# A change to a kernel

A Trainium2 kernel in raw Bass. Each change is traced through the code before it is run; then its result is given, and at the end why.

## The inputs

From the reference program:

~~~python
kernel_name = 'mk_decoder_postln_d1_seqx_r4_9ea57d'
~~~

The reference program's inputs, by name, type and shape:

~~~text
x: float32 [8, 256, 512]
ctx_2048: float32 [8, 256, 512]
mask_BxS2_ik0: int32 [8, 256]
L0_attn_W_Q: float32 [16, 512, 128]
L0_attn_W_K: float32 [16, 512, 128]
L0_attn_W_V: float32 [16, 512, 128]
L0_attn_W_O: float32 [16, 128, 512]
L0_attn_b_Q: float32 [16, 128]
L0_attn_b_K: float32 [16, 128]
L0_attn_b_V: float32 [16, 128]
L0_attn_b_O: float32 [512]
L0_xattn_Wq: float32 [512, 512]
L0_xattn_bq: float32 [512]
L0_xattn_Wk: float32 [512, 512]
L0_xattn_bk: float32 [512]
L0_xattn_Wv: float32 [512, 512]
L0_xattn_bv: float32 [512]
L0_xattn_Wo: float32 [512, 512]
L0_xattn_bo: float32 [512]
L0_xattn_ln_gamma: float32 [512]
L0_xattn_ln_beta: float32 [512]
L0_xattn_residual_scale: float32 []
L0_ffn_w1: float32 [2048, 512]
L0_ffn_b1: float32 [2048]
L0_ffn_gamma: float32 [2048]
L0_ffn_beta: float32 [2048]
L0_ffn_w2: float32 [512, 2048]
L0_ffn_b2: float32 [512]
~~~

## The kernel

This version passes the check below. Parts that the changes do not touch are left out, as marked.

~~~python
from contextlib import ExitStack
import concourse.bass as bass
from concourse import mybir
F32 = mybir.dt.float32
F32R = mybir.dt.float32r
BF16 = mybir.dt.bfloat16
I32 = mybir.dt.int32
ALU = mybir.AluOpType
ACT = mybir.ActivationFunctionType
AX_X = mybir.AxisListType.X
P = 128
def decoder_layer(nc, T, out):
    B, S, D = T["x"].shape
# ... lines 14 to 17 left out
    CH = D // P
# ... lines 19 to 23 left out
    XD = D // XH
# ... lines 25 to 30 left out
    with ctx:
        def sem(name):
            return ctx.enter_context(nc.semaphore(name))
        def keep(name, shape, dt=F32):
            return ctx.enter_context(nc.sbuf_tensor(name, shape, dt))
        acc = keep("acc", [P, TILES, D])
        ident = keep("ident", [P, P])
        bank = [ctx.enter_context(nc.psum_tensor(f"bank{i}", [P, 512], F32)) for i in range(8)]
# ... lines 39 to 74 left out
def wait(eng, sem, value):
    if isinstance(value, int) and value <= 0:
        return
    eng.wait_ge(sem, value)
def self_attention(nc, T, env, keep):
    (acc, ident, bank, const_in, acc_in, o_added, UNITS, CH, D, W, S, LW, PAIRS, GROUPS, TILES,
     SELF_SCALE) = (env[n] for n in (
         "acc ident bank const_in acc_in o_added UNITS CH D W S LW PAIRS GROUPS TILES SELF_SCALE").split())
# ... lines 83 to 89 left out
    with ExitStack() as ctx:
        def sem(name):
            return keep.enter_context(nc.semaphore(name))
        def sb(name, shape, dt=F32):
            return ctx.enter_context(nc.sbuf_tensor(name, shape, dt))
# ... lines 95 to 118 left out
        inv = sb("inv", [P, 2, 2])
# ... lines 120 to 147 left out
        def live(t, lag):
            return not isinstance(t, int) or 0 <= t - lag < UNITS
# ... lines 150 to 167 left out
        def sync(sp):
            xT = T["xT"]
            for w in range(PAIRS):
                sp.dma_start(acc[:, 4 * w:4 * w + 4, :], xT[:, :, w * W:(w + 1) * W]).then_inc(xT_in[w], 16)
                if w == 0:
                    for n in range(STG):
                        sp.dma_start(stage[:, n, :], T["w_self"][0, n]).then_inc(stage_in[n], 16)
                    for dst, src in ((qk_bias, T["qk_bias"]), (cos, T["cos"]), (sin, T["sin"]),
                                     (tri, T["tri"]), (ident, T["ident"])):
# ... lines 177 to 187 left out
        def tensor(pe):
            def three(ps, pairs):
                last = None
                for n, (ah, al, bh, bl) in enumerate(pairs):
                    pe.matmul(ps, ah, bh, start=n == 0, stop=False)
                    pe.matmul(ps, ah, bl, start=False, stop=False)
                    last = pe.matmul(ps, al, bh, start=False, stop=n == len(pairs) - 1)
                return last
            def project(t, k, which):
                h, w = k % 2, k // 2
                piece = (QP, KP)[which][h]
                if k < 2:
                    wait(pe, w_ready, (t - h) + (piece + 1))
                if which == 0 and h == 0:
                    wait(pe, x_split, 4 * (w + 1))
                wait(pe, qk_turned, (t - 1) * 2 + which + 1)
                three((psQ, psK)[which][:, :],
                      [(w_hi[:, piece, c * P:(c + 1) * P], w_lo[:, piece, c * P:(c + 1) * P],
                        x_hi[:, c, w * W:(w + 1) * W], x_lo[:, c, w * W:(w + 1) * W]) for c in range(CH)]
                      ).then_inc(qk_proj, 1)
            def project_v(t, k):
                h, w = k % 2, k // 2
                if k == 0:
                    wait(pe, w_ready, t + (V1 + 1))
                wait(pe, v_ready, t)
                for j in range(2):
                    tok = slice((4 * w + 2 * h + j) * P, (4 * w + 2 * h + j + 1) * P)
                    wv = [(w_hi[:, V0 + c // 2, (c % 2) * 256:(c % 2 + 1) * 256],
                           w_lo[:, V0 + c // 2, (c % 2) * 256:(c % 2 + 1) * 256]) for c in range(CH)]
                    last = three(psV[:, j * 256:(j + 1) * 256],
                                 [(x_hi[:, c, tok], x_lo[:, c, tok], wv[c][0], wv[c][1]) for c in range(CH)])
                last.then_inc(v_proj, 1)
# ... lines 220 to 228 left out
            def turn(u, b):
                pe.wait_ge(p_normed, u * 2 + b + 1)
                wait(pe, pT_ready, u * 2 + b)
                for n in range(3):
                    last = pe.transpose(psT[:, n * P:(n + 1) * P], p[:, b, n * P:(n + 1) * P], ident[:])
                last.then_inc(turned, 1)
            def mix(u, k, b):
# ... lines 236 to 243 left out
                last = pe.matmul(psZ[:, o + P:o + S], v[:, w % 2, 2 * b + 1, h * P:(h + 1) * P],
                                 pT[:, b, S:LW], start=False, stop=True)
                if b == 1:
                    last.then_inc(z_mm, 1)
            def output(t, k, j):
# ... lines 249 to 254 left out
                tok = slice((first + j) * P, (first + j + 1) * P)
# ... lines 256 to 259 left out
            def emit(t, k, i):
# ... lines 261 to 266 left out
                if live(t, 0):
                    project(t, k, 0)
# ... lines 269 to 272 left out
                if live(t, 0):
                    project(t, k, 1)
# ... lines 275 to 281 left out
                if live(t, 0):
                    project_v(t, k)
# ... lines 284 to 286 left out
        def vector(dve):
            for n in range(TILES):
                w, c = n // CH, n % CH
                dve.wait_ge(x_rounded, n + 1)
                tok = slice(w * W, (w + 1) * W)
                nc.vector.tensor_tensor(x_lo[:, c, tok], acc[:, n, :], x_hi[:, c, tok].bitcast(F32),
                                        ALU.subtract).then_inc(x_split, 1)
# ... lines 294 to 305 left out
            def rope(t, k, which, g2):
# ... lines 307 to 310 left out
                for o, i, tab, dst in ((slice(0, P), slice(0, P), cos, rope_a),
                                       (slice(0, 64), slice(64, P), sin, rope_b),
                                       (slice(64, P), slice(0, 64), sin, rope_b)):
                    n = i.stop - i.start
                    last = nc.vector.scalar_tensor_tensor(
                        dst[o, which, :].rearrange("p (b s) -> p b s", b=2),
                        ps[i, :].rearrange("p (b s) -> p b s", b=2), bias[i],
                        tab[i, :].unsqueeze(1).broadcast_to([n, 2, S]), ALU.add, ALU.mult)
                last.then_inc(qk_turned, 1)
# ... lines 320 to 323 left out
            def invert(u, b):
                dve.wait_ge(total_ready, u * 2 + b + 1)
                nc.vector.tensor_scalar(total_e[:, b, :], total[:, b, :], 1e-6, None, ALU.add
# ... lines 327 to 329 left out
                nc.vector.reciprocal(inv[:, b, :], total_e[:, b, :]).then_inc(inv_ready, 1)
            def v_out(u, k, vb):
# ... lines 332 to 334 left out
                nc.vector.tensor_tensor(v[:, w % 2, 2 * h:2 * h + 2, :],
                                        psV[:, :].rearrange("p (j n) -> p j n", j=2),
                                        vb.unsqueeze(1).broadcast_to([P, 2, 256]), ALU.add
                                        ).then_inc(v_ready, 1)
            def z_low(u, k):
# ... lines 340 to 343 left out
                nc.vector.tensor_tensor(z_lo[:, w % 2, h, :], psZ[:, :], z_hi[:, w % 2, h, :].bitcast(F32),
                                        ALU.subtract).then_inc(z_ready, 1)
            def add_output(t, k, j):
# ... lines 347 to 352 left out
                nc.vector.tensor_tensor(tile, psO[:, :], tile, ALU.add).then_inc(o_added, 1)
            def emit(t, k, i):
# ... lines 355 to 360 left out
                if live(t, 1):
                    v_out(t - 1, (k - 1) % 8, v_bias[:, bass.ds(group(t, k, i, 1) * 256, 256)])
# ... lines 363 to 381 left out
        def scalar(act):
            for n in range(TILES):
# ... lines 384 to 386 left out
                nc.scalar.copy(x_hi[:, c, w * W:(w + 1) * W], acc[:, n, :]).then_inc(x_rounded, 1)
# ... lines 388 to 393 left out
            def exps(u, b):
                act.wait_ge(max_ready, u * 2 + b + 1)
                act.wait_ge(abs_ready, u * 2 + b + 1)
                nc.scalar.activation(e[:, b, 0:P], e[:, b, 0:P], ACT.Exp, bias=neg_max[:, b, 0:1])
                nc.scalar.activation(e[:, b, P:LW], e[:, b, P:LW], ACT.Exp, bias=neg_max[:, b, 1:2]
                                     ).then_inc(e_ready, 1)
# ... lines 400 to 405 left out
            def take_turned(u, b):
                act.wait_ge(turned, u * 2 + b + 1)
                wait(act, z_mm, u)
                nc.scalar.copy(pT[:, b, :], psT[:, 0:LW]).then_inc(pT_ready, 1)
            def z_high(u, k):
# ... lines 411 to 414 left out
                nc.scalar.copy(z_hi[:, w % 2, h, :], psZ[:, :]).then_inc(zh_ready, 1)
            def round_piece(g, n):
                act.wait_ge(stage_in[n % STG], g * (PIECES // STG * 16) + (n // STG + 1) * 16)
                nc.scalar.copy(w_hi[:, n, :], stage[:, n % STG, :]).then_inc(w_rounded, 1)
# ... lines 419 to 436 left out
            def emit(t, k, i):
# ... lines 438 to 445 left out
                if live(t, 1):
                    exps(t - 1, 0)
                    abs_and_sign(t - 1, 1)
                    exps(t - 1, 1)
# ... lines 450 to 455 left out
        def gpsimd(pool):
            def split_low(n, g_done):
                pool.wait_ge(w_rounded, g_done + (n + 1))
                nc.gpsimd.tensor_tensor(w_lo[:, n, :], stage[:, n % STG, :], w_hi[:, n, :].bitcast(F32),
                                        ALU.subtract).then_inc(w_ready, 1)
            def add_rope(t, k, which):
                pool.wait_ge(qk_turned, t * 2 + which + 1)
                wait(pool, scores, (t - 2) * 2 + 2)
                nc.gpsimd.tensor_tensor(qk[:, k % 2, which, :], rope_a[:, which, :], rope_b[:, which, :],
                                        ALU.add).then_inc(qk_ready, 1)
            def norm(u, b):
                pool.wait_ge(inv_ready, u * 2 + b + 1)
                for rows, cols in ((0, slice(0, P)), (1, slice(P, LW))):
                    n = cols.stop - cols.start
                    last = nc.gpsimd.tensor_tensor(p[:, b, cols], p[:, b, cols],
                                                   inv[:, b, rows:rows + 1].broadcast_to([P, n]), ALU.mult)
                last.then_inc(p_normed, 1)
# ... lines 473 to 495 left out
def cross_attention(nc, T, env, keep):
    (acc, ident, bank, o_added, x2_ready, B, CH, D, S, TILES, CROSS_SCALE, LN_EPS, UNITS) = (env[n] for n in (
        "acc ident bank o_added x2_ready B CH D S TILES CROSS_SCALE LN_EPS UNITS").split())
    K_, V_, Q_, O_ = 0, 4, 8, 12
    PIECES, STG = 16, 4
    HEADS_IN = 4
    H = P // HEADS_IN
    ATTEND_DONE = TILES * 8
    psS, psA, psP, psO = bank[0:4], bank[4], (bank[5], bank[6]), bank[7]
    LIMIT = 50.0
    v_proj = env["shared_sems"]["v_proj"]
    with ExitStack() as ctx:
        def sem(name):
            return keep.enter_context(nc.semaphore(name))
        def sb(name, shape, dt=F32):
            return ctx.enter_context(nc.sbuf_tensor(name, shape, dt))
        w_hi = sb("xw_hi", [P, PIECES, 512], F32R)
        w_lo = sb("xw_lo", [P, PIECES, 512], F32R)
        stage = sb("xstage", [P, STG, 512])
        c_raw = sb("c_raw", [P, CH, S])
        x1 = sb("x1", [P, 2, D])
# ... lines 517 to 523 stand in the diff
        x_lo = sb("x1_lo", [P, CH, S], F32R)
        o_hi = sb("o_hi", [P, 2, CH, S], F32R)
# ... lines 526 to 533 stand in the diff
        gamma = sb("gamma", [P, D])
        beta = sb("beta", [P, D])
        q_bias = sb("xq_bias", [P, CH])
        q_bias_s = sb("q_bias_s", [P, CH])
        k_bias = sb("xk_bias", [P, CH])
        mask_i = sb("mask_i", [P, TILES], I32)
        mask = sb("mask", [P, TILES, 2])
# ... lines 541 to 562 left out
        kq_out = sem("kq_out")
        v_out = sem("v_out")
        t_rounded = sem("t_rounded")
        t_out = sem("t_out")
        s_mm = sem("s_mm")
        clipped = sem("clipped")
        e_ready = sem("xe_ready")
# ... lines 570 to 575 stand in the diff
        y_out = sem("y_out")
        biased = sem("biased")
        guarded = [sem(f"guarded{i}") for i in range(3)]
        rooted = [sem(f"rooted{i}") for i in range(3)]
        stat_done = [sem(f"stat_done{i}") for i in range(3)]
        aggr_done = [sem(f"aggr_done{i}") for i in range(3)]
# ... lines 582 to 597 left out
        def live(b, back=0):
            return not isinstance(b, int) or 0 <= b - back < B
        def before(b, i):
            return (b, i - 1) if i else (b - 1, CH - 1)
        def sync(sp):
# ... lines 603 to 612 left out
            for dst, src in ((b_o, "b_o"), (vb, "xv_bias"), (ob, "xo_bias"), (gamma, "ln_gamma"),
# ... lines 614 to 624 left out
        def tensor(pe):
            def three(ps, pairs):
                for n, (ah, al, bh, bl) in enumerate(pairs):
                    pe.matmul(ps, ah, bh, start=n == 0, stop=False)
                    pe.matmul(ps, ah, bl, start=False, stop=False)
                    last = pe.matmul(ps, al, bh, start=False, stop=n == len(pairs) - 1)
                return last
# ... lines 632 to 634 left out
            def project_k(b, o):
                if b is not None and isinstance(b, int) and b == 0:
                    pe.wait_ge(w_ready, K_ + o + 1)
                if o == 0:
                    pe.wait_ge(c_ready, b + 1)
                if o == 0:
                    wait(pe, kq_out, b * 8 - 1)
                elif o == 1:
                    wait(pe, kq_out, b * 8)
                elif o == 2:
                    pe.wait_ge(kq_out, b * 8 + 2)
                else:
                    pe.wait_ge(v_out, b * 2 + 1)
                ps = psP[(0, 1, 1, 0)[o]]
                feature_chunk(ps, K_, o, c_hi, c_lo).then_inc(kq_mm, 1)
            def project_v(b, j):
                if isinstance(b, int) and b == 0:
                    pe.wait_ge(w_ready, V_ + 4)
                pe.wait_ge(kq_out, b * 8 + (1, 3)[j])
                tok = slice(j * P, (j + 1) * P)
                three(psP[j][:, :], [(c_hi[:, c, tok], c_lo[:, c, tok], w_hi[:, V_ + c, :], w_lo[:, V_ + c, :])
                                     for c in range(CH)]).then_inc(v_mm, 1)
            def turn_x(b, j):
                pe.wait_ge(x1_ready, b * 2 + j + 1)
                if j == 0:
                    pe.wait_ge(kq_out, b * 8 + 4)
                else:
                    pe.wait_ge(v_out, b * 2 + 2)
                for c in range(CH):
                    last = pe.transpose(psP[j][:, c * P:(c + 1) * P],
                                        x1[:, j, c * P:(c + 1) * P], ident[:])
                last.then_inc(t_mm, 1)
            def project_q(b, o):
                if isinstance(b, int) and b == 0:
                    pe.wait_ge(w_ready, Q_ + o + 1)
                if o == 0:
                    pe.wait_ge(t_out, b * 2 + 2)
# ... lines 672 to 681 stand in the diff
                wait(pe, clipped, (b * CH + c) * HEADS_IN)
                for kt in range(2):
                    for h in range(HEADS_IN):
                        rows = slice(h * H, (h + 1) * H)
                        last = pe.matmul(psS[h][:, kt * S:(kt + 1) * S], kT[rows, par, c, kt * P:(kt + 1) * P],
                                         qT[rows, par, c, :], start=True, stop=True)
                last.then_inc(s_mm, 1)
            def mix(b, par, c):
# ... lines 690 to 705 stand in the diff
                if j == 0:
                    pe.wait_ge(o_ready, b * CH + CH)
                wait(pe, y_out, b * 2 + j)
                tok = slice(j * P, (j + 1) * P)
                three(psO[:, :], [(o_hi[:, par, c, tok], o_lo[:, par, c, tok], w_hi[:, O_ + c, :], w_lo[:, O_ + c, :])
                                  for c in range(CH)]).then_inc(o_mm, 1)
            pe.wait_ge(o_added, ATTEND_DONE)
            def emit(b, par):
                for i in range(CH):
                    if live(b):
                        score(b, par, i)
                    pb, pc = before(b, i)
                    if live(pb):
                        mix(pb, par if i else 1 - par, pc)
# ... lines 720 to 733 stand in the diff
            dve.wait_ge(consts, 2)
            nc.vector.tensor_scalar(mask[:, :, 1], mask[:, :, 0], -1.0, LIMIT, ALU.add, ALU.mult).then_inc(consts, 1)
            nc.vector.tensor_tensor(rs2[:], rs[:], rs[:], ALU.mult).then_inc(consts, 1)
            nc.vector.tensor_scalar(q_bias_s[:], q_bias[:], CROSS_SCALE, None, ALU.mult).then_inc(consts, 1)
            def take_mask(b, par):
                nc.vector.tensor_copy(mask_now[:, par, :, :], mask[:, bass.ds(b * 2, 2), :]).then_inc(mask_ready, 1)
            def clip(b, c):
                dve.wait_ge(s_mm, b * CH + c + 1)
                for h in range(HEADS_IN):
                    nc.vector.tensor_scalar(e[:, c % 2, h, :], psS[h][:, :], LIMIT, -LIMIT, ALU.min, ALU.max
                                            ).then_inc(clipped, 1)
            def norm(b, c):
# ... lines 746 to 759 stand in the diff
                nc.vector.tensor_tensor(x_lo[:, :, tok], psP[j][:, :].rearrange("p (c t) -> p c t", c=CH),
                                        x_hi[:, :, tok].bitcast(F32), ALU.subtract).then_inc(t_out, 1)
            def statistics(n, b, j, src, first_free):
                i = b * 2 + j
                if first_free is not None:
                    wait(dve, *first_free)
# ... lines 766 to 769 left out
            def guard_variance(n, b):
                dve.wait_ge(aggr_done[n], b * 2 + 2)
                wait(dve, rooted[n], b)
                if n == 1:
                    nc.vector.tensor_scalar(guard[:, n, :], mv[:, n, :, 1], rs2[:], LN_EPS, ALU.mult, ALU.add
                                            ).then_inc(guarded[n], 1)
                else:
                    nc.vector.tensor_scalar(guard[:, n, :], mv[:, n, :, 1], LN_EPS, None, ALU.add
# ... lines 778 to 783 left out
            def x1_norm(b):
                dve.wait_ge(rooted[0], b + 1)
                wait(dve, x1_kept, b * 2)
                for j in range(2):
                    nc.vector.tensor_scalar(x1[:, j, :], acc[:, tile_at(b, j), :], mv[:, 0, j, 0:1],
                                            rstd[:, 0, j:j + 1], ALU.subtract, ALU.mult).then_inc(x1_ready, 1)
            def take_y(b, par, j):
                dve.wait_ge(o_mm, b * 2 + j + 1)
                wait(dve, summed, (b - 1) * 2)
                nc.vector.tensor_tensor(y[:, par, j, :], psO[:, :], ob[:], ALU.add).then_inc(y_out, 1)
# ... lines 794 to 797 left out
            def scale_y(b, par):
# ... lines 799 to 802 left out
                for j in range(2):
                    nc.vector.tensor_scalar(y[:, par, j, :], y[:, par, j, :], mv[:, 1, j, 0:1], rstd_s[:, j:j + 1],
                                            ALU.subtract, ALU.mult).then_inc(z_done, 1)
# ... lines 806 to 810 left out
            def x2_norm(b):
                dve.wait_ge(rooted[2], b + 1)
                for j in range(2):
                    nc.vector.tensor_scalar(acc[:, tile_at(b, j), :], acc[:, tile_at(b, j), :], mv[:, 2, j, 0:1],
                                            rstd[:, 2, j:j + 1], ALU.subtract, ALU.mult).then_inc(x2_ready, 1)
            def emit(b, par):
                for i in range(CH):
                    if live(b):
                        clip(b, i)
                    if i == 3 and live(b + 1):
                        take_mask(b + 1, 1 - par)
                    pb, pc = before(b, i)
                    if live(pb):
                        norm(pb, pc)
# ... lines 825 to 830 stand in the diff
                    if i == 1:
                        if live(b, 1):
                            take_y(b - 1, 1 - par, 0)
                        if live(b + 1):
                            take_v(b + 1, 1 - par, 1)
                            x1_norm(b + 1)
# ... lines 837 to 847 left out
        def scalar(act):
            def round_piece(n):
                act.wait_ge(stage_in[n % STG], (n // STG + 1) * 16)
                nc.scalar.copy(w_hi[:, n, :], stage[:, n % STG, :]).then_inc(w_rounded, 1)
            def round_c(b):
# ... lines 853 to 855 left out
                nc.scalar.copy(c_hi[:], c_raw[:]).then_inc(c_rounded, 1)
# ... lines 857 to 864 left out
            def take_k(b, par, o):
                act.wait_ge(kq_mm, b * 8 + o + 1)
                nc.scalar.activation(kT[:, par, o, :], psP[(0, 1, 1, 0)[o]][:, 0:S], ACT.Identity,
                                     bias=k_bias[:, o:o + 1]).then_inc(kq_out, 1)
            def take_q(b, par, o):
                act.wait_ge(kq_mm, b * 8 + 4 + o + 1)
                nc.scalar.activation(qT[:, par, o, :], psP[o % 2][:, 0:S], ACT.Identity, scale=CROSS_SCALE,
                                     bias=q_bias_s[:, o:o + 1]).then_inc(kq_out, 1)
            def round_x(b, j):
                act.wait_ge(t_mm, b * 2 + j + 1)
                tok = slice(j * P, (j + 1) * P)
                nc.scalar.copy(x_hi[:, :, tok], psP[j][:, :].rearrange("p (c t) -> p c t", c=CH)
                               ).then_inc(t_rounded, 1)
            def keep_x(b, j):
                act.wait_ge(x1_ready, b * 2 + j + 1)
                nc.scalar.copy(acc[:, tile_at(b, j), :], x1[:, j, :]).then_inc(x1_kept, 1)
            def exps(b, par, c, heads):
                n = b * CH + c
                if c == 0 and heads[0] == 0:
                    act.wait_ge(mask_ready, b + 1)
                for h in heads:
                    act.wait_ge(clipped, n * HEADS_IN + h + 1)
                    for kt in range(2):
                        part = e[:, c % 2, h, kt * S:(kt + 1) * S]
                        last = nc.scalar.activation(part, part, ACT.Exp, scale=mask_now[:, par, kt, 0:1],
# ... lines 890 to 906 stand in the diff
                            take_k(nb, npar, 2 * i)
                            take_k(nb, npar, 2 * i + 1)
                        elif i == 2:
                            round_x(nb, 0)
                            round_x(nb, 1)
                            keep_x(nb, 0)
# ... lines 913 to 920 left out
            bodies(act, emit)
        def gpsimd(pool):
            def split_low(n):
                pool.wait_ge(w_rounded, n + 1)
                nc.gpsimd.tensor_tensor(w_lo[:, n, :], stage[:, n % STG, :], w_hi[:, n, :].bitcast(F32),
                                        ALU.subtract).then_inc(w_ready, 1)
# ... lines 927 to 936 stand in the diff
                    nc.gpsimd.tensor_tensor(tile, tile, b_o[:], ALU.add).then_inc(biased, 1)
            def root(n, b, free):
                pool.wait_ge(guarded[n], b + 1)
                wait(pool, *free)
                nc.gpsimd.tensor_tensor(rstd[:, n, :], guard[:, n, :], m_half[:], ALU.pow).then_inc(rooted[n], 1)
            def finish_y(b, par):
                for j in range(2):
# ... lines 944 to 947 left out
                    nc.gpsimd.tensor_tensor(tile, tile, beta[:], ALU.add).then_inc(betaed, 1)
                    pool.wait_ge(x1_kept, b * 2 + j + 1)
                    pool.wait_ge(betaed, b * 2 + j + 1)
                    nc.gpsimd.tensor_tensor(acc[:, tile_at(b, j), :], acc[:, tile_at(b, j), :], tile, ALU.add
# ... lines 952 to 955 left out
            split_c(0)
            for n in range(STG, 2 * STG):
                split_low(n)
            pool.wait_ge(small_in, SMALL)
            add_bias(0)
            for n in range(2 * STG, PIECES):
# ... lines 962 to 970 stand in the diff
                        root(0, b + 1, (x1_ready, (b + 1) * 2))
                    if i == 2:
                        if live(b + 2):
                            if not (isinstance(b, int) and b + 2 == 0):
                                add_bias(b + 2)
                        if live(b, 1):
# ... lines 977 to 985 left out
def feed_forward(nc, T, out, env, keep):
    (acc, ident, bank, x2_ready, out_done, CH, D, F, FCH, TILES, LN_EPS, ROUND) = (env[n] for n in (
        "acc ident bank x2_ready out_done CH D F FCH TILES LN_EPS ROUND").split())
# ... lines 989 to 991 left out
    with ExitStack() as ctx:
        def sem(name):
            return keep.enter_context(nc.semaphore(name))
        def sb(name, shape, dt=F32):
            return ctx.enter_context(nc.sbuf_tensor(name, shape, dt))
        w_raw = [sb("w1_raw", [P, CH, F]), sb("w2_raw", [P, FCH, D])]
        w1 = sb("w1", [P, CH, F], BF16)
        w2 = sb("w2", [P, FCH, D], BF16)
# ... lines 1000 to 1002 left out
        b2 = sb("b2", [P, D])
        ident_b = sb("ident_b", [P, P], BF16)
        ones = sb("fones", [P, P])
# ... lines 1006 to 1008 left out
        xt = sb("xt", [P, D])
        xq = sb("xq", [P, D], BF16)
        xT = sb("xT", [P, CH, P], BF16)
        yb = sb("yb", [P, 2, D])
# ... lines 1013 to 1031 left out
        names = ("fsmall_in w_totals w_summed w_folded w_meant w_meaned w_inverted w_shifted w_cut "
                 "w_quantised fconsts xa_max xa_guard xa_inv xa_scale x_shifted xq_ready x_turned xT_ready f1 h_ready "
                 "gelu_ready h_stat h_aggr h_guarded h_rooted h_centred h_normed h_scaled h_shiftup ha_max "
                 "ha_guard ha_inv ha_scale h_shifted hq_ready h_turned hT_ready f2 y_ready y_summed y_stat y_aggr "
# ... lines 1036 to 1047 left out
        def live(t, lag=0):
            return not isinstance(t, int) or 0 <= t - lag < TILES
# ... lines 1050 to 1065 left out
        def tensor(pe):
            pe.wait_ge(s["w_folded"], 2)
            pe.matmul(psO[:, 0:2], ones[:], w_sum[:], start=True, stop=True).then_inc(s["w_meant"], 1)
            def turn_x(t):
                pe.wait_ge(s["xq_ready"], t + 1)
                wait(pe, s["xT_ready"], t)
                for c in range(CH):
                    last = pe.transpose(psX[:, :].bitcast(BF16)[:, c * P:(c + 1) * P], xq[:, c * P:(c + 1) * P],
                                        ident_b[:])
                last.then_inc(s["x_turned"], 1)
            def up(t):
# ... lines 1077 to 1079 left out
                for f in range(4):
                    wait(pe, s["h_ready"], t * 4 + f - 3)
                    for c in range(CH):
                        last = pe.matmul(psH[f][:, :], xT[:, c, :], w1[:, c, f * 512:(f + 1) * 512],
                                         start=c == 0, stop=c == CH - 1)
                    last.then_inc(s["f1"], 1)
            def turn_h(t, par):
                pe.wait_ge(s["hq_ready"], t + 1)
                wait(pe, s["hT_ready"], t * 2)
                for half in range(2):
                    for c in range(FCH // 2):
                        k = half * (FCH // 2) + c
                        last = pe.transpose(psT[half][:, :].bitcast(BF16)[:, c * P:(c + 1) * P],
                                            hq[:, par, k * P:(k + 1) * P], ident_b[:])
                    last.then_inc(s["h_turned"], 1)
            def down(t):
                pe.wait_ge(s["hT_ready"], t * 2 + 2)
                if isinstance(t, int) and t == 0:
                    pe.wait_ge(s["w_quantised"], 2)
                wait(pe, s["y_ready"], t)
                for k in range(FCH):
# ... lines 1101 to 1111 stand in the diff
            slots(pe, emit)
        def vector(dve):
            dve.wait_ge(x2_ready, TILES)
            nc.vector.memset(ones[:], 1.0)
            nc.vector.memset(m_half[:], -0.5)
            nc.vector.memset(rnd[:], ROUND).then_inc(s["fconsts"], 1)
            nc.vector.tensor_copy(ident_b[:], ident[:]).then_inc(s["fconsts"], 1)
            for n in range(2):
                for c in range(4):
                    dve.wait_ge(w_in[n][c], 16)
                    src = w_raw[n][:].rearrange("p a b -> p (a b)")[:, c * 2048:(c + 1) * 2048]
                    nc.vector.tensor_reduce(part[:, n, c * 4:(c + 1) * 4], src.rearrange("p (a b) -> p a b", a=4),
                                            AX_X, ALU.add, apply_absolute_value=True).then_inc(s["w_totals"], 1)
                dve.wait_ge(s["w_totals"], 4 * n + 4)
                nc.vector.tensor_reduce(w_sum[:, n:n + 1], part[:, n, :], AX_X, ALU.add).then_inc(s["w_folded"], 1)
            dve.wait_ge(s["w_meant"], 1)
            nc.vector.tensor_scalar(w_mean[:], psO[:, 0:2], 1.0 / (D * F), EPS, ALU.mult, ALU.max
                                    ).then_inc(s["w_meaned"], 1)
            dve.wait_ge(s["w_meaned"], 1)
            nc.vector.reciprocal(w_inv[:], w_mean[:]).then_inc(s["w_inverted"], 1)
            def quantise_weights(n):
# ... lines 1133 to 1135 left out
                for c in range(4):
                    cols = slice(c * 2048, (c + 1) * 2048)
                    dve.wait_ge(s["w_shifted"], n * 4 + c + 1)
                    nc.vector.tensor_scalar(flat[:, cols], raw[:, cols], ROUND, 1.0, ALU.subtract, ALU.min
# ... lines 1140 to 1142 left out
            def row_scale(src, a, names, t, dst, w):
# ... lines 1144 to 1149 left out
                nc.vector.reciprocal(a[:, 2:3], a[:, 1:2]).then_inc(v, 1)
# ... lines 1151 to 1153 left out
            def quantise_x(t, par):
# ... lines 1155 to 1158 left out
                wait(dve, s["xq_ready"], t)
                nc.vector.tensor_scalar(xt[:], tile, xa[:, 3:4], ROUND, ALU.mult, ALU.add).then_inc(s["x_shifted"], 1)
                dve.wait_ge(s["x_shifted"], t + 1)
                wait(dve, s["x_turned"], t)
                nc.vector.tensor_scalar(xq[:], xt[:], ROUND, QMAX, ALU.subtract, ALU.min).then_inc(s["xq_ready"], 1)
            def take_h(t, par):
# ... lines 1165 to 1171 stand in the diff
            def h_statistics(t, par):
                for f in range(4):
                    dve.wait_ge(s["gelu_ready"], t * 2 + f // 2 + 1)
                    if f == 0:
                        wait(dve, s["h_aggr"], t)
                    last = nc.vector.bn_stats(hstats[:, f, :], h[:, par, f * 512:(f + 1) * 512])
                last.then_inc(s["h_stat"], 1)
# ... lines 1179 to 1184 left out
                nc.vector.tensor_scalar(hg[:, 0:1], hmv[:, 1:2], LN_EPS, None, ALU.add)
                nc.vector.tensor_scalar(hg[:, 1:2], hmv[:, 0:1], -1.0, None, ALU.mult).then_inc(s["h_guarded"], 1)
            def h_scale(t, par):
                dve.wait_ge(s["h_shiftup"], t + 1)
                wait(dve, s["h_shifted"], t)
                row_scale(h[:, par, :], ha, ("ha_max", "ha_guard", "ha_inv", "ha_scale"), t,
                          dh[:, bass.ds(t, 1)], 1)
            def cut_h(t, par):
                dve.wait_ge(s["h_shifted"], t + 1)
                wait(dve, s["h_turned"], (t - 1) * 2)
                nc.vector.tensor_scalar(hq[:, par, :], h[:, par, :], ROUND, QMAX, ALU.subtract, ALU.min
                                        ).then_inc(s["hq_ready"], 1)
            def take_y(t, par):
                dve.wait_ge(s["f2"], t + 1)
                wait(dve, out_done2[par], (t - par) * 8)
                nc.vector.scalar_tensor_tensor(yb[:, par, :], psO[:, :], dh[:, bass.ds(t, 1)], b2[:],
                                               ALU.mult, ALU.add).then_inc(s["y_ready"], 1)
            def y_statistics(t, par):
# ... lines 1203 to 1210 left out
                wait(dve, s["y_rooted"], t)
                nc.vector.tensor_scalar(yg[:], ymv[:, 1:2], LN_EPS, None, ALU.add).then_inc(s["y_guarded"], 1)
            def y_norm(t, par):
                dve.wait_ge(s["y_rooted"], t + 1)
                nc.vector.tensor_scalar(yb[:, par, :], yb[:, par, :], ymv[:, 0:1], yr[:], ALU.subtract, ALU.mult
                                        ).then_inc(s["y_normed"], 1)
# ... lines 1217 to 1238 stand in the diff
        def scalar(act):
            act.wait_ge(s["w_inverted"], 1)
            for n in range(2):
                raw = w_raw[n][:].rearrange("p a b -> p (a b)")
                for c in range(4):
                    cols = slice(c * 2048, (c + 1) * 2048)
                    nc.scalar.activation(raw[:, cols], raw[:, cols], ACT.Identity, scale=w_inv[:, n:n + 1], bias=rnd[:]
                                         ).then_inc(s["w_shifted"], 1)
            def take_xT(t):
                act.wait_ge(s["x_turned"], t + 1)
                wait(act, s["f1"], t * 4)
                nc.scalar.copy(xT[:].rearrange("p c n -> p (c n)"), psX[:, :].bitcast(BF16)[:, 0:D]
                               ).then_inc(s["xT_ready"], 1)
            def take_hT(t):
                for half in range(2):
                    act.wait_ge(s["h_turned"], t * 2 + half + 1)
                    wait(act, s["f2"], t)
                    k = FCH // 2
                    nc.scalar.copy(hT[:, half * k:(half + 1) * k, :].rearrange("p c n -> p (c n)"),
                                   psT[half][:, :].bitcast(BF16)).then_inc(s["hT_ready"], 1)
            def gelu(t, par):
                for half in range(2):
                    act.wait_ge(s["h_ready"], t * 4 + half * 2 + 2)
                    cols = slice(half * 1024, (half + 1) * 1024)
                    nc.scalar.activation(h[:, par, cols], h[:, par, cols], ACT.Gelu).then_inc(s["gelu_ready"], 1)
            def norm_h(t, par):
                act.wait_ge(s["h_centred"], t + 1)
                nc.scalar.activation(h[:, par, :], h[:, par, :], ACT.Identity, scale=hr[:, 0:1], bias=hr[:, 1:2]
                                     ).then_inc(s["h_normed"], 1)
            def shift_h(t, par):
                act.wait_ge(s["ha_scale"], t + 1)
# ... lines 1270 to 1285 stand in the diff
            pool.wait_ge(s["fsmall_in"], 64)
            def root_h(t):
                pool.wait_ge(s["h_guarded"], t + 1)
                wait(pool, s["h_normed"], t)
                nc.gpsimd.tensor_tensor(hr[:, 0:1], hg[:, 0:1], m_half[:], ALU.pow).then_inc(s["h_rooted"], 1)
                pool.wait_ge(s["h_rooted"], t + 1)
                nc.gpsimd.tensor_tensor(hr[:, 1:2], hg[:, 1:2], hr[:, 0:1], ALU.mult).then_inc(s["h_centred"], 1)
            def affine_h(t, par):
# ... lines 1294 to 1296 left out
                nc.gpsimd.tensor_tensor(h[:, par, :], h[:, par, :], beta[:], ALU.add).then_inc(s["h_shiftup"], 1)
            def sum_y(t, par):
                pool.wait_ge(s["y_ready"], t + 1)
                nc.gpsimd.tensor_tensor(yb[:, par, :], yb[:, par, :], acc[:, bass.ds(t, 1), :].rearrange(
                    "p a d -> p (a d)"), ALU.add).then_inc(s["y_summed"], 1)
# ... lines 1302 to 1314 left out
def kernel(**inputs):
# ... lines 1316 to 1320 left out
    B, S, D = x.shape
    H, _, E = a["L0_attn_W_Q"].shape
    C = D // P
    def heads_first(w):
        return w.reshape(H // 2, 2, C, P, E).transpose(0, 1, 3, 2, 4).reshape(H // 2, 2, P, C * E)
# ... lines 1326 to 1328 left out
    wv = a["L0_attn_W_V"].reshape(H // 2, 2, C, P, E).transpose(0, 3, 2, 1, 4).reshape(H // 2, P, 2, C * E)
    wv = wv.transpose(0, 2, 1, 3)
    wo = a["L0_attn_W_O"].reshape(H // 2, 2, E, D)
    w_self = np.stack([wq[:, 0], wk[:, 0], wv[:, 0], wv[:, 1], wq[:, 1], wk[:, 1], wo[:, 0], wo[:, 1]], axis=1)
    def out_chunks(w):
        return w.reshape(C, P, C, P).transpose(0, 3, 2, 1).reshape(C, P, D)
    def in_chunks(w):
        return w.T.reshape(C, P, D)
# ... lines 1337 to 1341 left out
    lower = np.tril(np.ones((P, P), np.float32))
    arrays = {
# ... lines 1344 to 1350 left out
        "tri": np.concatenate([lower, np.ones((P, P), np.float32), lower], axis=1),
        "ident": np.eye(P, dtype=np.float32),
        "w1": a["L0_ffn_w1"].T.reshape(C, P, -1).transpose(1, 0, 2),
        "w2": a["L0_ffn_w2"].T.reshape(-1, P, D).transpose(1, 0, 2),
# ... lines 1355 to 1366 left out
    for name, value in arrays.items():
        value = np.ascontiguousarray(value)
        feeds[name + "_dram"] = value
        T[name] = nc.dram_tensor(name + "_dram", value.shape, mybir.dt.from_np(value.dtype), kind="ExternalInput").ap()
    out = nc.dram_tensor("out_dram", (B, S, D), F32, kind="ExternalOutput").ap()
# ... lines 1372 to 1375 left out
~~~

## The check

Each version is built for the chip and then run in the instruction-level simulator with its race detector on. The run must end, and the outputs must be finite and agree with the reference within bounds. A version can fail by a data race, a semaphore race, a deadlock, NaN or inf, wrong values, a read of memory that it has not written, or a refusal by the build. The simulator fills memory that was never written with NaN and refuses most reads of bytes that still belong to an earlier tile. The race detector takes semaphore waits and drains, with what follows from them, as order. Queue order serves between TensorE's matmuls and transposes, except in the row-tile case below; on another engine it does not order a compute instruction's write after an earlier compute instruction's read, whatever the distance. It also counts as data races, when nothing orders them, two engines on one PSUM bank and 32-partition quadrant, reads included; two matmuls from different row tiles of one tiling mode into one bank and quadrant; and two Pool instructions in which different Q7 cores both read or both write the same 16 partitions, the cores being counted from each operand's start partition. A wait on an engine's compute instruction covers its earlier compute instructions. Most reads of SBUF or PSUM bytes last written under another tensor's name are refused, padding included.

## Change 1, to the kernel above

~~~diff
--- before.py
+++ after.py
@@ -517,7 +517,7 @@
         y = sb("y", [P, 2, 2, D])
         qT = sb("qT", [P, 2, CH, S])
         kT = sb("kT", [P, 2, CH, S])
-        v = sb("xv", [P, 2, 2, D])
+        v = sb("xv", [P, 2, 2, HEADS_IN * CH, H + 1])
         c_hi = sb("c_hi", [P, CH, S], F32R)
         c_lo = sb("c_lo", [P, CH, S], F32R)
         x_hi = sb("x1_hi", [P, CH, S], F32R)
@@ -526,8 +526,7 @@
         o_lo = sb("o_lo", [P, 2, CH, S], F32R)
         e = sb("xe", [P, 2, HEADS_IN, 2 * S])
         o32 = sb("o32", [P, 2, S])
-        inv = sb("xinv", [P, S])
-        ones = sb("ones", [P, H])
+        inv = sb("xinv", [P, 2 * HEADS_IN])
         b_o = sb("b_o", [P, D])
         vb = sb("vb", [P, D])
         ob = sb("ob", [P, D])
@@ -570,6 +569,7 @@
         av_mm = sem("av_mm")
         inverted = sem("inverted")
         normed = sem("normed")
+        o_turned = sem("o_turned")
         o_rounded = sem("o_rounded")
         o_ready = sem("o_ready")
         o_mm = sem("xo_mm")
@@ -672,10 +672,10 @@
                 elif o >= 2:
                     pe.wait_ge(kq_out, b * 8 + 4 + (o - 1))
                 feature_chunk(psP[o % 2], Q_, o, x_hi, x_lo).then_inc(kq_mm, 1)
-            PARTS = ((lambda b: (project_k(b, 0), project_k(b, 1), project_v(b, 0))),
-                     (lambda b: (project_k(b, 2), project_k(b, 3), project_v(b, 1))),
-                     (lambda b: (turn_x(b, 0), turn_x(b, 1), project_q(b, 0))),
-                     (lambda b: (project_q(b, 1), project_q(b, 2), project_q(b, 3))))
+            PARTS = (((project_k, 0),), ((project_k, 1), (project_v, 0))), \
+                    (((project_k, 2),), ((project_k, 3), (project_v, 1))), \
+                    (((turn_x, 0), (turn_x, 1)), ((project_q, 0),)), \
+                    (((project_q, 1),), ((project_q, 2), (project_q, 3)))
             def score(b, par, c):
                 if c == 0:
                     pe.wait_ge(kq_out, b * 8 + 8)
@@ -690,16 +690,20 @@
                 if c == 0:
                     pe.wait_ge(v_out, b * 2 + 2)
                 pe.wait_ge(e_ready, (b * CH + c + 1) * HEADS_IN)
-                wait(pe, normed, b * CH + c)
-                for half in range(2):
-                    for kt in range(2):
-                        for h in range(HEADS_IN):
-                            rows = slice(h * H, (h + 1) * H)
-                            left = v[:, par, kt, c * P + h * H:c * P + (h + 1) * H] if half == 0 else ones[:]
-                            last = pe.matmul(psA[rows, half * S:(half + 1) * S], left,
-                                             e[:, c % 2, h, kt * S:(kt + 1) * S], start=kt == 0, stop=kt == 1,
-                                             tile_position=(0, h * H))
+                wait(pe, o_ready, b * CH + c)
+                for qt in range(2):
+                    for h in range(HEADS_IN):
+                        at = (qt * HEADS_IN + h) * (H + 1)
+                        for kt in range(2):
+                            last = pe.matmul(psA[:, at:at + H + 1],
+                                             e[:, c % 2, h, kt * S + qt * P:kt * S + (qt + 1) * P],
+                                             v[:, par, kt, c * HEADS_IN + h, :], start=kt == 0, stop=kt == 1)
                 last.then_inc(av_mm, 1)
+            def turn_o(b, c):
+                pe.wait_ge(normed, b * CH + c + 1)
+                for qt in range(2):
+                    last = pe.transpose(psA[:, qt * P:(qt + 1) * P], o32[:, c % 2, qt * P:(qt + 1) * P], ident[:])
+                last.then_inc(o_turned, 1)
             def output(b, par, j):
                 if isinstance(b, int) and b == 0:
                     pe.wait_ge(w_ready, O_ + 4)
@@ -720,14 +724,20 @@
                     if i in (1, 2) and live(b, 1):
                         output(b - 1, 1 - par, i - 1)
                     if live(b + 1):
-                        PARTS[i](b + 1)
+                        for project, n in PARTS[i][0]:
+                            project(b + 1, n)
+                    if live(pb):
+                        turn_o(pb, pc)
+                    if live(b + 1):
+                        for project, n in PARTS[i][1]:
+                            project(b + 1, n)
             bodies(pe, emit)
         def tile_at(b, j):
             return b * 2 + j
         def vector(dve):
             dve.wait_ge(o_added, ATTEND_DONE)
             dve.wait_ge(small_in, SMALL)
-            nc.vector.memset(ones[:], 1.0)
+            nc.vector.memset(v[:, :, :, :, H:H + 1], 1.0)
             nc.vector.memset(m_half[:], -0.5)
             nc.vector.tensor_scalar(mask[:, :, 0], mask_i[:], 0.5, None, ALU.is_gt).then_inc(consts, 1)
             nc.vector.tensor_scalar(rs[:], rs_raw[:], 0.0, 0.3, ALU.max, ALU.min).then_inc(consts, 1)
@@ -746,14 +756,21 @@
                 n = b * CH + c
                 dve.wait_ge(av_mm, n + 1)
                 wait(dve, normed, n)
-                nc.vector.reciprocal(inv[:], psA[:, S:2 * S]).then_inc(inverted, 1)
+                groups = psA[:, 0:2 * HEADS_IN * (H + 1)].rearrange("p (g e) -> p g e", e=H + 1)
+                nc.vector.reciprocal(inv[:], groups[:, :, H]).then_inc(inverted, 1)
                 dve.wait_ge(inverted, n + 1)
-                wait(dve, o_ready, n - 1)
-                nc.vector.scalar_tensor_tensor(o32[:, c % 2, :], psA[:, 0:S], 1.0 / (1.0 + 1e-8), inv[:],
+                nc.vector.scalar_tensor_tensor(o32[:, c % 2, :].rearrange("p (g e) -> p g e", e=H),
+                                               groups[:, :, 0:H], 1.0 / (1.0 + 1e-8),
+                                               inv[:].unsqueeze(2).broadcast_to([P, 2 * HEADS_IN, H]),
                                                ALU.mult, ALU.mult).then_inc(normed, 1)
+            def o_low(b, par, c):
+                dve.wait_ge(o_rounded, b * CH + c + 1)
+                nc.vector.tensor_tensor(o_lo[:, par, c, :], psA[:, 0:S], o_hi[:, par, c, :].bitcast(F32),
+                                        ALU.subtract).then_inc(o_ready, 1)
             def take_v(b, par, j):
                 dve.wait_ge(v_mm, b * 2 + j + 1)
-                nc.vector.tensor_tensor(v[:, par, j, :], psP[j][:, :], vb[:], ALU.add).then_inc(v_out, 1)
+                nc.vector.tensor_tensor(v[:, par, j, :, 0:H], psP[j][:, :].rearrange("p (h d) -> p h d", d=H),
+                                        vb[:].rearrange("p (h d) -> p h d", d=H), ALU.add).then_inc(v_out, 1)
             def take_x(b, j):
                 dve.wait_ge(t_rounded, b * 2 + j + 1)
                 tok = slice(j * P, (j + 1) * P)
@@ -825,6 +842,11 @@
                     if i == 0:
                         if live(b, 2):
                             scale_y(b - 2, par)
+                    if live(pb) and i:
+                        o_low(pb, par, pc)
+                    elif live(pb):
+                        o_low(pb, 1 - par, pc)
+                    if i == 0:
                         if live(b + 1):
                             take_v(b + 1, 1 - par, 0)
                             x1_statistics(b + 1)
@@ -890,17 +912,17 @@
                                                     bias=mask_now[:, par, kt, 1:2])
                     last.then_inc(e_ready, 1)
             def round_o(b, par, c):
-                act.wait_ge(normed, b * CH + c + 1)
-                nc.scalar.copy(o_hi[:, par, c, :], o32[:, c % 2, :]).then_inc(o_rounded, 1)
+                act.wait_ge(o_turned, b * CH + c + 1)
+                nc.scalar.copy(o_hi[:, par, c, :], psA[:, 0:S]).then_inc(o_rounded, 1)
             def emit(b, par):
                 for i in range(CH):
                     if live(b):
                         exps(b, par, i, (0, 1))
                     pb, pc = before(b, i)
+                    if live(b):
+                        exps(b, par, i, (2, 3))
                     if live(pb):
                         round_o(pb, par if i else 1 - par, pc)
-                    if live(b):
-                        exps(b, par, i, (2, 3))
                     if live(b + 1):
                         nb, npar = b + 1, 1 - par
                         if i < 2:
@@ -927,10 +949,6 @@
             def split_c(b):
                 pool.wait_ge(c_rounded, b + 1)
                 nc.gpsimd.tensor_tensor(c_lo[:], c_raw[:], c_hi[:].bitcast(F32), ALU.subtract).then_inc(c_ready, 1)
-            def split_o(b, par, c):
-                pool.wait_ge(o_rounded, b * CH + c + 1)
-                nc.gpsimd.tensor_tensor(o_lo[:, par, c, :], o32[:, c % 2, :], o_hi[:, par, c, :].bitcast(F32),
-                                        ALU.subtract).then_inc(o_ready, 1)
             def add_bias(b):
                 for j in range(2):
                     tile = acc[:, tile_at(b, j), :]
@@ -962,9 +980,6 @@
                 split_low(n)
             def emit(b, par):
                 for i in range(CH):
-                    pb, pc = before(b, i)
-                    if live(pb):
-                        split_o(pb, par if i else 1 - par, pc)
                     if i == 0 and live(b, 2):
                         finish_y(b - 2, par)
                     if i == 1 and live(b + 1):
@@ -1101,11 +1116,10 @@
                     last = pe.matmul(psO[:, :], hT[:, k, :], w2[:, k, :], start=k == 0, stop=k == FCH - 1)
                 last.then_inc(s["f2"], 1)
             def emit(t, par):
-                if live(t, 2):
-                    turn_h(t - 2, par)
                 if live(t):
                     up(t)
                 if live(t, 2):
+                    turn_h(t - 2, par)
                     down(t - 2)
                 if live(t + 1):
                     turn_x(t + 1)
@@ -1165,7 +1179,7 @@
                 for f in range(4):
                     dve.wait_ge(s["f1"], t * 4 + f + 1)
                     if f == 0:
-                        wait(dve, s["h_shifted"], t - 1)
+                        wait(dve, s["hq_ready"], t - 1)
                     cols = slice(f * 512, (f + 1) * 512)
                     nc.vector.scalar_tensor_tensor(h[:, par, cols], psH[f][:, :], dx[:, par:par + 1], b1[:, cols],
                                                    ALU.mult, ALU.add).then_inc(s["h_ready"], 1)
@@ -1217,22 +1231,22 @@
             quantise_weights(0)
             dve.wait_ge(s["fsmall_in"], 64)
             def emit(t, par):
+                if live(t, 2):
+                    cut_h(t - 2, par)
                 if live(t, 3):
                     take_y(t - 3, 1 - par)
                 if live(t):
                     take_h(t, par)
                 if live(t, 3):
                     y_statistics(t - 3, 1 - par)
-                if live(t, 1):
-                    h_scale(t - 1, 1 - par)
                 if live(t + 1):
                     quantise_x(t + 1, 1 - par)
                 if live(t, 3):
                     y_norm(t - 3, 1 - par)
-                if live(t, 1):
-                    cut_h(t - 1, 1 - par)
                 if live(t):
                     h_statistics(t, par)
+                if live(t, 1):
+                    h_scale(t - 1, 1 - par)
                 if isinstance(t, int) and t == 0:
                     quantise_weights(1)
             slots(dve, emit)
@@ -1270,16 +1284,16 @@
                 nc.scalar.activation(h[:, par, :], h[:, par, :], ACT.Identity, scale=ha[:, 3:4], bias=rnd[:]
                                      ).then_inc(s["h_shifted"], 1)
             def emit(t, par):
+                if live(t):
+                    gelu(t, par)
                 if live(t, 2):
                     take_hT(t - 2)
                 if live(t):
-                    gelu(t, par)
+                    norm_h(t, par)
+                if live(t + 1):
+                    take_xT(t + 1)
                 if live(t, 1):
                     shift_h(t - 1, 1 - par)
-                if live(t + 1):
-                    take_xT(t + 1)
-                if live(t):
-                    norm_h(t, par)
             slots(act, emit)
         def gpsimd(pool):
             pool.wait_ge(s["fconsts"], 1)
~~~

### Trace

1. The diff by hunk, in order.
- `v`: [P,2,2,D] becomes [P,2,2,16,33]. `inv` becomes [P,8], `ones` is removed, semaphore `o_turned` is added.
- `PARTS` becomes pairs of (function, index) lists.
- `mix` now writes token-major output in psA (bank 4), 8 groups of 33 columns. `turn_o` transposes `o32` back into psA.
- PE `emit` runs half of PARTS, then `turn_o`, then the rest.
- The DVE memset goes to the v column at H. `norm` uses grouped views. `o_low` replaces Pool `split_o`. `take_v` writes 0:H.
- ACT `round_o` reads psA after `o_turned`, and `exps(2,3)` moves ahead of it.
- FFN: PE runs `up` before `turn_h`; `take_h` waits on `hq_ready`; DVE and ACT `emit` are reordered, with `cut_h` one slot later.

2. Sizes. v goes from 2048 to 2112 floats (+256 bytes per partition); inv falls from 1024 to 32 bytes; ones (128 bytes) goes. The net is a shrink, so space is not at risk.

3. `mix` shapes. lhsT is `e[:, c % 2, h, kt*S+qt*P : kt*S+(qt+1)*P]`, 128 keys by 128 queries; rhs is `v[:, par, kt, c*HEADS_IN+h, :]`, 128 by 33. The last group starts at 7*33 = 231 and ends at 264, within the 512 columns of one bank. Does `start=kt == 0` destroy another group? The Trainium skill's PSUM page says the first-matmul flag clears written-bits over the whole bank, not data. Each group runs kt 0 and kt 1 back to back before the next opens, so none is open when bits are cleared. Row tiles: K is 128, so one row tile.

4. Values. Column 32 of a group is the sum of e, since v there is 1.0. `groups[:, :, H]` is [P,8] with step 33. The multiply writes `o32` as 8 by 32, column qt*128 + h*32 + d. Transposing each 128-wide half gives features on partitions and tokens at qt*128, the old layout of o_hi. `scalar_tensor_tensor` has one PSUM tensor input, with `inv` broadcast from SBUF. All legal and right.

5. The ones column: who writes it before PE reads? The memset precedes `take_v` on DVE, and PE waits `v_out`, b*2+2, a later DVE increment. `take_v` never touches column 32 in either parity. Do the bytes still serve self-attention? DVE first runs `wait_ge(o_added, ATTEND_DONE)`; the final adds follow the PE outputs that consume that phase's chains. The view [P,2,2,16,1] has uniform step 33 (16*33 and 32*33 continue it), so it collapses to one run of 64.

6. psA hand-offs for n = b*4+c. `av_mm` n+1 leads to reciprocal and multiply on DVE; `normed` n+1 to transposes; `o_turned` n+1 to the ACT copy; `o_rounded` n+1 to `o_low`; `o_ready` n+1 to the next mix, which has `wait(pe, o_ready, b * CH + c)`. n=0 skips that last wait legitimately; n=1 needs 1; the last n needs B*4-1. Every cross-engine use of the bank is in one chain. `inv` is rewritten only after `wait(dve, normed, n)`, and read after `inverted` n+1.

7. Reuse of `o32`, `o_hi`, `o_lo`. o32[c%2] was last read by `turn_o` n-2, which PE ran before mix n, so `av_mm` n+1 covers it. o_hi/o_lo parity slots were read by `output(b-2, ...)`, issued in slots 1 and 2 of body b-1; `turn_o(b,0)` comes in slot 1 of body b. `o_turned` covers those reads for ACT, and `o_rounded` carries it to DVE. `e[c%2]` is still guarded by score n following mix n-2 on PE.

8. Does the cross-attention order deadlock? Slot 0: PE does score, mix, K0, `turn_o`, K1, V0. `turn_o` needs only `norm`, which needs mix. V0 needs `take_k` 0, after `round_o` on ACT, which needs `turn_o`. K1 needs all `take_q` of the earlier batch, done in the preceding body. Slot 1: K2 needs `kq_out` from slot 0. Slot 2: `turn_x` needs `x1_norm` and `take_v` 1 of DVE slot 1; Q0 needs `t_out`, after `round_x`, with `turn_o` already issued. Slot 3: Q1 has no further wait in the shown branch; Q2 follows `turn_o`. `exps(2,3)` needs only clips, all four issued ahead of `norm`. In the first body (-1) `live(pb)` is false; at b=B only slot 0 runs `mix`, `turn_o`, `norm`, `o_low` and `round_o`, on the same condition everywhere.

9. Parities in `o_low`: for i>0 `par`, for i=0 `1 - par`, agreeing with `round_o`. The nested tuples of PARTS give two lists per entry, and all uses shown are changed.

10. Removed block. Pool loses the wait on `o_rounded`. Of its remaining work shown, `root` waits on `guarded` and `free`, `split_c` on `c_rounded`, the final add on `x1_kept` and `betaed`. Lines inside `finish_y` are left out, and no shown line leans on `split_o`.

11. FFN buffers. Slot t: `cut_h(t-2, par)` reads h[par], then `take_h(t, par)` writes h[par]. Is the same-engine write after read closed? `wait(dve, s["hq_ready"], t - 1)` is met exactly by that cut; for t=0,1 it is skipped and no earlier tile exists. hq[par] waits `h_turned` (t'-1)*2, which is `turn_h(t'-2)` done. h_ready, psT and psO waits are unchanged: `down(t-2)` needs `y_ready` t-2 from `take_y(t-3)`.

12. Moving `h_scale(t-1)` after `h_statistics(t)` removes a wait that covered Pool's read of `hg` from t-1. Is `hg` now raced? `h_statistics(t)` waits `gelu_ready` of t; ACT ran `norm_h(t-1)` one slot earlier, which waited `h_centred` t, set after Pool's reads. That covers it, and Pool's own wait on `h_guarded` covers DVE's old read of hmv. `ha` is guarded by `wait(dve, s["h_shifted"], t)` inside `h_scale`. For ymv, `cut_h(t-2)` waits `shift_h(t-2)`, behind `norm_h(t-1)` on ACT, which orders `y_norm(t-4)`; in the tail the old order had no such help either, and those waits are in left-out lines.

13. FFN progress. Slot t: `up(t)` needs `xT_ready`, from ACT slot t-1. `cut_h(t-2)` needs `shift_h(t-2)`, last on ACT in slot t-1, which needs `h_scale(t-2)`, last on DVE in slot t-1. ACT `take_xT(t)` ahead of it needs `turn_x(t)`, after `down(t-3)`, which needs `take_hT(t-3)`, earlier on ACT. `norm_h(t)` needs `h_statistics(t)`, ahead of `h_scale(t-1)`. No cycle. Pool's emit order is left out; the moves newly need `root_h(t)` reached there ahead of ACT's `take_xT(t+1)` and `shift_h(t-1)`, since `norm_h(t)` now comes first; `h_scale(t-1)` needs `affine_h(t-1)` reached as before, and its `norm_h(t-1)` is finished a slot earlier. Tail: at t=TILES+1 the last cut, turn and down run; at TILES+2 the last `take_y`, an already existing lag.

14. Weighing. No fault survives. The riskiest new access is the three-engine sharing of bank 4, closed by `wait(pe, o_ready, b * CH + c)` behind `o_rounded`; next is h[par], closed by the `hq_ready` wait. Residual doubt lies in unprinted FFN and Pool lines. The forecast is a pass.

Verdict before the run: it passes the check (chance of passing: 83 in 100).

### Result

The version passed the check.

## Why change 1 passed

A near version failed with a data race:

~~~text
RaceCondition: Single-core race (core 0)
WRITE(h) without proper synchronization with prior op READ(h) which is DVE instruction #2012, but this WRITE is only synchronized with DVE instructions through #2011.
Prior Instruction I-6341 : DVE TensorScalarPtr wait:S[f_h_shifted]>=1 out=[dt.bfloat16@hq_set:[[4096, 128], [1, 2048]]] in=[dt.float32@h_set:[[4096, 128], [1, 2048]], 12582912, 127] op0=AluOpType.subtract reverse0=False op1=AluOpType.min reverse1=False apply_transpose=False is_tensor_scalar_addr=False is_scalar_tensor_tensor=False is_tensor_tensor_scan=False negate_second_output=False  update:S[f_hq_ready]++1
[cut]
~~~

From that version to this one:

~~~diff
--- before.py
+++ after.py
@@ -1180,5 +1180,5 @@
                     dve.wait_ge(s["f1"], t * 4 + f + 1)
                     if f == 0:
-                        wait(dve, s["h_shifted"], t - 1)
+                        wait(dve, s["hq_ready"], t - 1)
                     cols = slice(f * 512, (f + 1) * 512)
                     nc.vector.scalar_tensor_tensor(h[:, par, cols], psH[f][:, :], dx[:, par:par + 1], b1[:, cols],
~~~

The weak place is the feed-forward buffer h. `cut_h(t-2)` now opens a DVE slot and reads `h[:, par, :]`; `take_h(t, par)` then overwrites the same half.

By the check's rule, queue order on an engine other than TensorE does not order a write after an earlier read. A semaphore chain must cover the read.

Before the change PE ran `turn_h(t - 2)`, which waits `hq_ready`, ahead of `up(t)`. So the `f1` wait in `take_h` covered the cut. With `up(t)` first, `f1` no longer does.

The near version kept `wait(dve, s["h_shifted"], t - 1)`. ACT raises that semaphore before the cut may begin; the cut itself waits for it, so it cannot show that the cut's read has ended. The message names that read: DVE instruction #2012, waiting `S[f_h_shifted]>=1`, out hq, update `f_hq_ready`. It is `cut_h(0)`. The write is ordered only through #2011; it is likely `take_h` at t=2, since the message does not print it.

`wait(dve, s["hq_ready"], t - 1)` closes it: `cut_h(t-2)` raises `hq_ready` to t-1, so at t=2 the wait asks for 1, which completion of #2012 gives.

On a chip. No chip run of this version is shown, and a pass in the simulator leaves that open.

The trace in hindsight. The forecast was right. Step 11 decided it: it named the same-engine write after read on h[par] and closed it with the `hq_ready` wait, whose count t-1 is exactly what `cut_h(t-2)` reaches. It did not say that the moved `turn_h` had supplied this order through `f1`.

Steps 12 and 13 leaned partly on left-out lines (ymv in the tail, Pool's emit order), and step 10 on unprinted Pool lines; the pass settles these for the simulator only.

To carry over. When an engine's blocks are reordered so that a producer runs before a consumer's wait, check each same-engine overwrite that relied on that chain. The replacement, unless it is an explicit drain, must be a wait for a count raised by the last reader itself, by a later compute instruction of its engine, or by work that follows a wait for that reader or a drain of its engine behind it, not for a count the reader also waits for.
